# A change to a kernel

A Trainium2 kernel in Tile. Each change is traced through the code before it is run; then its result is given, and at the end why.

## The inputs

The reference program's inputs, by name, type and shape:

~~~text
x: float32 [4, 64, 64, 256]
L0_conv_in_w: float32 [256, 256]
L0_conv_in_b: float32 [256]
L0_conv_out_w: float32 [256, 256]
L0_conv_out_b: float32 [256]
L0_conv_off_w: float32 [256, 144]
L0_conv_off_b: float32 [144]
L0_conv_mask_w: float32 [256, 72]
L0_conv_mask_b: float32 [72]
L0_conv_dw_k: float32 [256, 1, 3, 3]
L0_conv_bn_g: float32 [256]
L0_conv_bn_b: float32 [256]
L0_conv_bn_m: float32 [256]
L0_conv_bn_v: float32 [256]
L1_attn_Wt: float32 [256, 32]
L1_attn_Wx: float32 [32, 256]
L1_attn_bh: float32 [32]
L1_attn_Wa: float32 [32, 1]
L1_attn_ba: float32 [1]
L1_ffn_attention_mask: float32 [8, 1, 1, 4096]
L1_ffn_wr: float32 [256, 1]
L1_ffn_br: float32 [1]
L1_ffn_w1: float32 [256, 1024]
L1_ffn_b1: float32 [1024]
L1_ffn_w2: float32 [1024, 256]
L1_ffn_b2: float32 [256]
~~~

## The kernel

This version passes the check below. Parts that the changes do not touch are left out, as marked.

~~~python
import functools
from contextlib import ExitStack, contextmanager
from types import SimpleNamespace
import concourse.bass as bass
import concourse.tile as tile
from concourse import mybir
from concourse._compat import with_exitstack
from concourse.masks import make_identity
F32 = mybir.dt.float32
R32 = mybir.dt.float32r
I32 = mybir.dt.int32
AF = mybir.ActivationFunctionType
ALU = mybir.AluOpType
AX = mybir.AxisListType
PSUM = bass.MemoryType.PSUM
P = 128
NB, H, W, C = 4, 64, 64, 256
L = H * W
NT = L // P
CC = C // P
G, K2 = 8, 9
GP = G * K2
CG = C // G
GH = G // CC
PITCH = 66
NPOS = (H + 4) * PITCH + 4
SLAB = 8
WIN = 5
QX, QY = 16, 8
WX, WY = QX + WIN - 1, QY + WIN - 1
HALF = WX // 2 * WY
RUN = ((WIN - 1) * WY + WIN) * G
SLOTS = 4
STEPS = 7 * (H // QY) * (W // QX) + 12
LEAD = 2
U = 32
QB = 512
NQ = L // QB
PVB = 8
KC = 128
REACH = 40.0
KH = 2048
FF = 1024
NSEL = L // 2 - 1
NSORT = L // 2
@with_exitstack
def layers_kernel(ctx: ExitStack, tc: tile.TileContext, a, out: bass.AP):
# ... lines 48 to 52 left out
    def scratch(name, shape, dtype=F32):
        return [nc.dram_tensor(f"{name}{n}", shape, dtype, kind="Internal").ap() for n in range(NB)]
# ... lines 55 to 58 left out
    band_d = [nc.dram_tensor(f"band{i}", [P, 2 * HALF * G], F32, kind="Internal").ap() for i in range(SLOTS)]
# ... lines 60 to 66 left out
    const = ctx.enter_context(tc.tile_pool(name="const", bufs=1))
    def load_const(pool, name, shape, src):
        t = pool.tile(shape, F32, name=name)
        nc.sync.dma_start(out=t, in_=src)
        return t
    def load_columns(pool, name, src):
        n = src.shape[0] // P
        return load_const(pool, name, [P, n, 1], src.rearrange("(k p o) -> p k o", p=P, o=1))
    def load_rows(pool, name, src):
        return load_const(pool, name, [P, src.shape[0]], src.partition_broadcast(P))
    ident = const.tile([P, P], F32, name="ident")
    make_identity(nc, ident)
    eps5 = const.tile([P, 1], F32, name="eps5")
    nc.vector.memset(eps5, 1e-5)
    one_c = const.tile([P, 1], F32, name="one_c")
    nc.vector.memset(one_c, 1.0)
    large = const.tile([P, NB], I32, name="large")
    wide = const.tile([1, NB], I32, name="wide")
    omax = const.tile([P, NB, NT], F32, name="omax")
    tmv = const.tile([P, NT, 2], F32, name="tmv")
    wr = load_rows(const, "wr", a["L1_ffn_wr"].rearrange("d o -> (d o)"))
    br = load_rows(const, "br", a["L1_ffn_br"])
    txy = const.tile([P, 2, GP], F32, name="txy")
    gi = const.tile([P, GP], F32, name="gi")
    with tc.tile_pool(name="iot", bufs=1) as iot:
        it = iot.tile([P, 3, GP], I32, name="it")
# ... lines 93 to 97 left out
    def inv_std(pool, var, n, tag):
        r = pool.tile([P, n], F32, tag=tag, name=tag)
        nc.scalar.activation(r, var, AF.Sqrt, bias=eps5)
        nc.vector.reciprocal(r, r)
        return r
    cb = ctx.enter_context(tc.tile_pool(name="cb", bufs=1))
# ... lines 104 to 106 left out
    wqk = cb.tile([P, CC, 4, U], F32, name="wqk")
    bqk = cb.tile([P, 1], F32, name="bqk")
    wa2 = cb.tile([P, 1], F32, name="wa2")
# ... lines 110 to 118 left out
    top = cb.tile([P, 1], F32, name="top")
    nshift = cb.tile([P, 1], F32, name="nshift")
# ... lines 121 to 124 left out
    sel = cb.tile([P, 2, P], F32, name="sel")
    csel = cb.tile([P, 2], F32, name="csel")
    with tc.tile_pool(name="selp", bufs=1) as sp, tc.tile_pool(name="ps_c", bufs=2, space=PSUM) as ps_c:
        wxr = load_const(sp, "wxr", [U, C], a["L1_attn_Wx"])
        for k in range(CC):
            px = ps_c.tile([P, U], F32, tag="pw", name="px")
# ... lines 131 to 134 left out
        ip = sp.tile([P, 2], I32, name="ip")
        fp = sp.tile([P, 2], F32, name="fp")
# ... lines 137 to 140 left out
        grp = sp.tile([P, 4], F32, name="grp")
        bit = sp.tile([P, P], I32, name="bit")
        bitf = sp.tile([P, P], F32, name="bitf")
        acc = sp.tile([P, P], F32, name="acc")
        for blk, (size, first, count) in enumerate(((5, 0, 4), (6, 20, 2))):
# ... lines 146 to 166 left out
            pc = ps_c.tile([P, 1], F32, tag="pw", name="pc")
# ... lines 168 to 174 left out
    below = cb.tile([P, P], F32, name="below")
# ... lines 176 to 179 left out
    ones = cb.tile([P, P], F32, name="ones")
    nc.vector.memset(ones, 1.0)
    tok = cb.tile([P, NT, 2], F32, name="tok")
    slotr = cb.tile([P, P], F32, name="slotr")
    spare = cb.tile([P, 1], F32, name="spare")
    part = cb.tile([P, 1], I32, name="part")
    nibble = cb.tile([P, 15], I32, name="nibble")
    nc.gpsimd.iota(nibble, pattern=[[1, 15]], base=1, channel_multiplier=0)
    with tc.tile_pool(name="iot2", bufs=1) as iot:
        it = iot.tile([P, NT], I32, name="it2")
# ... lines 190 to 192 left out
        it3 = iot.tile([P, P], I32, name="it3")
# ... lines 194 to 198 left out
    def rows(i):
        return slice(i * P, (i + 1) * P)
    S = SimpleNamespace(gather=True, hold=False, fills=None, left=0, tables=[], listing=True)
    @contextmanager
    def scope(*pools):
        with ExitStack() as st:
            for name, bufs, psum in pools:
                kw = {"space": PSUM} if psum else {}
                setattr(S, name, st.enter_context(tc.tile_pool(name=name, bufs=bufs, **kw)))
            yield
            for name, _, _ in pools:
                delattr(S, name)
    keep = tc.keep_in_program_order
    in_order = mybir.DependencyInfo(mybir.DependencyClass.Sync, mybir.DependencyReason.DATA)
    class Pinned:
        def __init__(self, engine):
            self.engine = engine
        def __getattr__(self, name):
            op = getattr(self.engine, name)
            return lambda *args, **kw: keep(op(*args, **kw))
    pinned = Pinned(nc.vector)
    def offsets_and_weights(images, slab):
# ... lines 221 to 223 left out
        inb2 = ca.tile([P, C], F32, name="inb2")
        inbl = ca.tile([P, C], F32, name="inbl")
        inside = ca.tile([P, PITCH + P + 1], F32, name="inside")
# ... lines 227 to 235 left out
        def by_offset(dst, both, masks):
            for o in range(2):
                nc.vector.tensor_copy(
                    dst[:, o * GP : (o + 1) * GP].rearrange("p (s g) -> p s g", g=G),
                    both.rearrange("p (g s o) -> p o s g", s=K2, o=2)[:, o],
                )
            nc.vector.tensor_copy(
                dst[:, 2 * GP :].rearrange("p (s g) -> p s g", g=G), masks.rearrange("p (g s) -> p s g", s=K2)
            )
        womr = S.a_ld.tile([P, CC, 3 * GP], F32, tag="xt", name="womr")
        nc.sync.dma_start(out=womr[:, :, : 2 * GP], in_=a["L0_conv_off_w"].rearrange("(k p) f -> p k f", p=P))
        nc.sync.dma_start(out=womr[:, :, 2 * GP :], in_=a["L0_conv_mask_w"].rearrange("(k p) f -> p k f", p=P))
        wom = ca.tile([P, CC, 3 * GP], F32, name="wom")
        for k in range(CC):
            by_offset(wom[:, k], womr[:, k, : 2 * GP], womr[:, k, 2 * GP :])
        ombr = S.a_ld.tile([P, 3 * GP], F32, tag="xt", name="ombr")
        nc.sync.dma_start(out=ombr[:, : 2 * GP], in_=a["L0_conv_off_b"].partition_broadcast(P))
        nc.sync.dma_start(out=ombr[:, 2 * GP :], in_=a["L0_conv_mask_b"].partition_broadcast(P))
        omb = ca.tile([P, 1, 3 * GP], F32, name="omb")
# ... lines 255 to 262 left out
        bnsh = ca.tile([P, CC], F32, name="bnsh")
        nc.vector.tensor_mul(bnsh, bns, bnm.rearrange("p k o -> p (k o)"))
        nc.vector.tensor_sub(bnsh, bnb.rearrange("p k o -> p (k o)"), bnsh)
        gavg = ca.tile([P, P // 8, 8], F32, name="gavg")
# ... lines 267 to 272 left out
        w5b = [ca.tile([P, slab, WIN, WY * G], F32, name=f"w5{i}") for i in range(2)]
        for w5 in w5b:
            nc.gpsimd.memset(w5, 0.0)
        diag = ca.tile([P, CC, K2, P], F32, name="diag")
# ... lines 277 to 279 left out
        def front(n):
            xn = S.a_xn.tile([P, CC, PITCH, PITCH], F32, tag="xn", name="xn")
# ... lines 282 to 286 left out
            st = S.a_sm.tile([P, CC, 8, 6], F32, tag="st", name="st")
            mv = S.a_sm.tile([P, CC, 2], F32, tag="mv", name="mv")
            gm = S.a_sm.tile([P, CC], F32, tag="gm", name="gm")
            gv = S.a_sm.tile([P, CC], F32, tag="gv", name="gv")
            gavgf = gavg.rearrange("p a b -> p (a b)")
            xts, ptfs, pgs = {}, {}, []
            def load(s):
                xts[s] = S.a_ld.tile([P, 4, C], F32, tag="xt", name="xt")
                nc.sync.dma_start(
                    out=xts[s], in_=x_d[n, s * 512 : (s + 1) * 512].rearrange("(t p) c -> p t c", p=P)
                )
            def turned(s):
# ... lines 299 to 303 left out
                for k in range(CC):
                    pt = S.a_t.tile([P, 4, P], F32, tag="pt", name="pt")
# ... lines 306 to 315 left out
            def counted(s):
                for k, ptf in enumerate(ptfs.pop(s)):
                    vec.bn_stats(st[:, k, s, :], ptf)
            def of_group(src):
                pgs.append(S.a_t.tile([P, CC], F32, tag="pt", name="pg"))
                pe.matmul(pgs[-1], gavgf, src, start=True, stop=True)
            def means():
                for k in range(CC):
                    vec.bn_aggr(mv[:, k, :], st[:, k].rearrange("p s f -> p (s f)"))
            def variances():
                vec.tensor_copy(gm, pgs[0])
                vec.tensor_sub(gv, mv[:, :, 0], gm)
                vec.tensor_mul(gv, gv, gv)
                vec.tensor_add(gv, gv, mv[:, :, 1])
            def normalised():
                gr = inv_std(S.a_sm, pgs[1], CC, "gr")
                vec.scalar_tensor_tensor(gm, gm, -1.0, gr, ALU.mult, ALU.mult)
                for k in range(CC):
                    inner = xn[:, k, 1 : 1 + H, 1 : 1 + W]
                    nc.scalar.activation(
                        inner, inner, AF.Identity, bias=gm[:, k : k + 1], scale=gr[:, k : k + 1]
                    )
# ... lines 338 to 349 left out
        for s, (one, two, three, four) in front(images[0]).items():
            for step in (one, three, two, four):
                step()
        def image(at):
# ... lines 354 to 356 left out
            def projection(s):
                for i in range(8 * s, 8 * s + 8 + s // 3):
# ... lines 359 to 361 left out
                    pm = S.a_m.tile([P, C], F32, tag="pm", name="pm")
# ... lines 363 to 369 left out
                    xt = S.a_ld.tile([P, C], F32, tag="xt1", name="xt1", bufs=3)
# ... lines 371 to 378 left out
            def pairs(i):
                q0 = LEAD + 2 * PITCH + i * P
                x2 = S.a_ld.tile([P, 2, C], F32, tag="x2", name="x2", bufs=3)
                nc.sync.dma_start(
                    out=x2.rearrange("p c e -> p (c e)"),
                    in_=bass.AP(xt_d[n].tensor, xt_d[n].offset + q0 * C, [[C, P], [1, 2 * C]]),
                )
                tb = S.a_ld.tile([P, G, 2, CG], F32, tag="tb", name="tb", bufs=2)
                nc.scalar.copy(tb.rearrange("p g c e -> p c g e"), x2.rearrange("p c (g e) -> p c g e", g=G))
                nc.scalar.dma_start(out=tabw[q0 : q0 + P], in_=tb.rearrange("p g c e -> p (g c e)"))
            x1s, raws = {}, {}
            def convolution(s):
                x1 = S.a_wk.tile([P, CC, slab * P], F32, tag="x1", name="x1")
                x1s[s] = x1
                r0 = 2 * slab * s
                for k in range(CC):
# ... lines 395 to 406 left out
                    for o in range(0, slab * P, 512):
                        pc = S.a_m.tile([P, 8, W], F32, tag="pm", name="pc")
# ... lines 409 to 418 left out
            def taps(s):
                x1 = x1s.pop(s)
                raw = S.a_wk.tile([P, slab, 3 * GP], F32, tag="raw", name="raw")
                for t in range(0, slab, 2):
                    po = S.a_m.tile([P, 2, 3 * GP], F32, tag="pm", name="po")
# ... lines 424 to 433 left out
                red = S.a_sm.tile([P, slab, G, 1], F32, tag="red", name="red")
# ... lines 435 to 439 left out
            def window(s):
# ... lines 441 to 448 left out
                hat = S.a_w1p.tile([P, 3, slab, 2 * GP], F32, tag="hat", name="hat")
# ... lines 450 to 460 left out
                for ey in range(3):
                    mxy = S.a_w1p.tile([P, 3, slab, GP], F32, tag="mxy", name="mxy")
# ... lines 463 to 481 left out
        after = {}
# ... lines 483 to 515 left out
    def positions(fl, vec):
        pp = S.ps_m.tile([P, 2, NT], F32, tag="pm", name="pp")
        nc.tensor.matmul(pp[:, 0, :], below, fl, start=True, stop=True)
        nc.tensor.matmul(pp[:, 1, :], ones, fl, start=True, stop=True)
        before = [S.two.tile([P, NT], F32, tag=f"bf{i}", name=f"bf{i}") for i in range(2)]
# ... lines 521 to 530 left out
    def list_tokens(n):
        fl = S.two.tile([P, NT], F32, tag="fl", name="fl")
# ... lines 533 to 538 left out
        pl = S.ps_m.tile([P, 2], F32, tag="pm", name="pl")
        for i in range(NT):
            if i % 2 == 0:
                oh = S.sb.tile([P, 2, P], F32, tag="oh", name="oh")
# ... lines 543 to 547 left out
        ls = S.two.tile([P, 2], F32, tag="ls", name="ls")
        nc.vector.tensor_copy(ls, pl)
        uf = S.smp.tile([P, 1], F32, tag="uf", name="uf")
# ... lines 551 to 554 left out
    def exact_rows(n, uf, out_rows):
        ui = S.smp.tile([P, 1], I32, tag="ui", name="ui")
        nc.vector.tensor_copy(ui, uf)
        rf = S.smp.tile([P, 1], F32, tag="rf", name="rf")
        nc.vector.tensor_scalar(rf, uf, float(L - 1), None, ALU.min)
        ri = S.smp.tile([P, 4], I32, tag="rii", name="rii")
# ... lines 561 to 565 left out
        hw = S.smp.tile([P, 2], F32, tag="hw", name="hw")
        nc.vector.tensor_copy(hw, ri[:, 2:4])
        rw = S.dn.tile([P, 3 * GP], F32, tag="rw", name="rw")
# ... lines 569 to 572 left out
        xr = S.sb.tile([P, C], F32, tag="xre", name="xre", bufs=1)
# ... lines 574 to 578 left out
        pos = S.dn.tile([P, 2, GP], F32, tag="pos", name="pos")
# ... lines 580 to 585 left out
        ti = S.dn.tile([P, 2, GP], I32, tag="tii", name="tii")
        fl = S.dn.tile([P, 2, GP], F32, tag="flo", name="flo")
        gt = S.dn.tile([P, 2, GP], F32, tag="gtt", name="gtt")
# ... lines 589 to 598 left out
        wg = S.dn.tile([P, GP, 2, 2], F32, tag="wg", name="wg")
# ... lines 600 to 604 left out
        so = S.dn.tile([P, G, CG], F32, tag="so", name="so")
        for g in range(G):
            ga = S.dn.tile([P, K2, 2, 2, CG], F32, tag="ga", name="ga")
# ... lines 608 to 627 left out
        pt = S.ps_m.tile([P, CC, P], F32, tag="pm", name="pso")
# ... lines 629 to 631 left out
        sT = S.dn.tile([P, CC, P], F32, tag="sT", name="sT")
        nc.vector.tensor_copy(sT, pt)
        yield True
        pm = S.ps_m.tile([P, C], F32, tag="pm", name="pme")
        for k in range(CC):
            nc.tensor.matmul(pm, sT[:, k, :], outw[:, k, :], start=(k == 0), stop=(k == CC - 1))
        tt = S.dn.tile([P, C], F32, tag="tte", name="tte")
# ... lines 639 to 641 left out
    def put_rows(n, ui, tt):
        nc.gpsimd.indirect_dma_start(
            out=t_d[n], out_offset=bass.IndirectOffsetOnAxis(ap=ui, axis=0), in_=tt, in_offset=None
        )
    def sample_image(n, deep=1):
        S.left = STEPS
        exact, single, held = [], None, {}
# ... lines 649 to 652 left out
        def at(i):
            ty, tx = divmod(i, W // QX)
            return slice(QY * ty, QY * (ty + 1)), slice(QX * tx, QX * (tx + 1)), QY * ty, QX * tx
        def weights(i):
            ys, xs, _, _ = at(i)
            slot = band_d[i % SLOTS]
            pitch = 2 * HALF * G
            nc.sync.dma_start(
                out=bass.AP(slot.tensor, slot.offset, [[QX * pitch + G, QY], [pitch + WY * G, QX], [1, RUN]]),
                in_=wc_d[n].rearrange("(y x) c -> y x c", x=W)[ys, xs],
            )
            for b in range(2):
                wq = held[i, "w", b] = S.dn.tile([P, HALF * G], F32, tag="wq", name="wq", bufs=3)
                nc.sync.dma_start(out=wq, in_=slot[:, b * HALF * G : (b + 1) * HALF * G])
        def places(i):
            ys, xs, y0, x0 = at(i)
            for b in range(2):
                xw = held[i, "x", b] = S.dn.tile([P, C], F32, tag="xw", name="xw", bufs=4)
                q0 = LEAD + y0 * PITCH + x0 - 1 + b * WX // 2
                nc.sync.dma_start(
                    out=xw[:HALF],
                    in_=bass.AP(xt_d[n].tensor, xt_d[n].offset + q0 * C, [[C, WX // 2], [PITCH * C, WY], [1, C]]),
                )
            xr = held[i, "r"] = S.dn.tile([P, C], F32, tag="xr", name="xr", bufs=2)
            nc.sync.dma_start(out=xr, in_=x_d[n].rearrange("(y x) c -> y x c", x=W)[ys, xs])
            keep(nc.gpsimd.tensor_add(xr, xr, outb))
        def turned(i, f, b):
            pt = S.ps_m.tile([P, 4, P], F32, tag="pm", name="ptq")
            wq = held[i, "w", b].rearrange("p (q g) -> p g q", g=G)
            for g in range(4):
                keep(nc.tensor.transpose(pt[:HALF, g, :], wq[:, 4 * f + g, :], ident))
            def drain():
                wt = held[i, "t", f, b] = S.dn.tile([P, 4 * P], F32, tag="wt", name="wt", bufs=4)
                keep(nc.vector.tensor_copy(wt[:HALF], pt[:HALF].rearrange("p g q -> p (g q)")))
            return drain
        def summed(i, f):
            pm = S.ps_m.tile([P, P], F32, tag="pm", name="pmq")
# ... lines 690 to 697 left out
            def drain():
                if f == 0:
                    held[i, "a"] = S.dn.tile([P, CC, P], F32, tag="ac", name="ac", bufs=2)
                keep(nc.vector.tensor_copy(held[i, "a"][:, f, :], pm))
            return drain
        def sent(i):
            po = S.ps_m.tile([P, C], F32, tag="pm", name="poq")
            ac = held.pop((i, "a"))
            for f in range(CC):
                keep(nc.tensor.matmul(po, ac[:, f, :], outw[:, f, :], start=(f == 0), stop=(f == CC - 1)))
            def drain():
                ys, xs, _, _ = at(i)
                xr = held.pop((i, "r"))
                keep(nc.vector.tensor_add(xr, po, xr))
                nc.sync.dma_start(out=t_d[n][:L].rearrange("(y x) c -> y x c", x=W)[ys, xs], in_=xr)
            return drain
# ... lines 714 to 722 left out
        drains = []
        def fill(op):
            drains.append(op[0](*op[1:]) if op else lambda: None)
        for k, op in enumerate(order):
# ... lines 727 to 750 left out
        S.left = 0
    def sample_any(n):
# ... lines 753 to 755 left out
        ):
            cur = S.two.tile([P, 1], F32, tag="cur", name="cur")
# ... lines 758 to 764 left out
    def normalise(v, mv):
        r = inv_std(S.two, mv[:, :, 1], NT, "lnr")
        for i in range(NT):
            nc.vector.tensor_scalar(
                v[:, i, :C], v[:, i, :C], mv[:, i, 0:1], r[:, i : i + 1], ALU.subtract, ALU.mult
            )
    def row_stats(mv, row, vec=nc.vector):
        st = S.sb.tile([P, 6], F32, tag="st", name="st2")
        vec.bn_stats(st, row)
        vec.bn_aggr(mv, st)
    def load_tokens(v, src):
        for s in range(8):
            nc.sync.dma_start(
                out=v[:, 4 * s : 4 * s + 4, :C],
                in_=src[s * 512 : (s + 1) * 512].rearrange("(t p) c -> p t c", p=P),
            )
    def transpose4(dst, src, vec=nc.vector):
        pt = S.ps_d.tile([P, CC, 512], F32, tag="d", name="ptt")
        for k in range(CC):
            for t in range(4):
                nc.tensor.transpose(pt[:, k, t * P : (t + 1) * P], src[:, t, k * P : (k + 1) * P], ident)
        vec.tensor_copy(dst, pt)
    def attention_prep(n, v, vec):
# ... lines 788 to 790 left out
        mv = S.two.tile([P, NT, 2], F32, tag="mv", name="mv1")
# ... lines 792 to 796 left out
        nm = S.two.tile([P, NT], F32, tag="lnm", name="lnm")
# ... lines 798 to 801 left out
        least = S.two.tile([P, 8], F32, tag="least", name="least")
        pqs, mms, pks = {}, {}, {}
        def units(s):
            vT = S.rp.tile([P, CC, 512], F32, tag="r", name="vT")
            transpose4(vT, v[:, 4 * s : 4 * s + 4, :], vec)
            pqs[s] = S.ps_n.tile([P, 512], F32, tag="n", name="pq")
            for k in range(CC):
                nc.tensor.matmul(
                    pqs[s], wqk[:, k].rearrange("p j u -> p (j u)"), vT[:, k, :],
                    start=(k == 0), stop=(k == CC - 1),
                )
        def below_zero(s):
            mms[s] = S.sb.tile([P, 512], F32, tag="mm", name="mm", bufs=1)
            vec.tensor_scalar(mms[s], pqs.pop(s), bqk, 0.0, ALU.add, ALU.min)
        def feature(pk, name):
            full = S.rp.tile([P, 2, 512], F32, tag="r", name=f"{name}l")
            high = S.rp.tile([P, 2, 512], F32, tag="r", name=f"{name}h")
            S.tables.append(nc.scalar.activation(full, pk, AF.Exp))
            S.tables.append(nc.scalar.activation(high.bitcast(R32), pk, AF.Exp))
            return full, high
        def put(five, six, t, o):
            for blk, dsts in enumerate((five, six)):
                for dst in dsts:
                    nc.scalar.dma_start(out=dst[:, o], in_=t[:, blk, :])
        def products(s):
            mm = mms.pop(s)
            for which, half in (("k", slice(2 * U, 4 * U)), ("q", slice(0, 2 * U))):
                pk = S.ps_d.tile([P, 2, 512], F32, tag="d", name="pk")
                for blk in range(2):
                    nc.tensor.matmul(pk[:, blk, :], sel[half, blk, :], mm[half], start=True, stop=True)
                pks[s, which] = pk
                fes[s, which] = feature(pk, which)
        k5, k6 = (d[n].rearrange("(h s) g c -> h (s g) c", h=3) for d in (k5_d, k6_d))
        q5, q6, n5, n6 = (d[n].rearrange("(h s) g c -> h (s g) c", h=2) for d in (q5_d, q6_d, n5_d, n6_d))
        def halves(s):
# ... lines 837 to 842 left out
            nl = S.rp.tile([P, 2, 512], F32, tag="r", name="nl")
            nh = S.rp.tile([P, 2, 512], F32, tag="r", name="nh")
# ... lines 845 to 851 left out
        def rests(s):
            o = slice(s * 512, (s + 1) * 512)
            put((k5[1],), (k6[1],), fes.pop((s, "k"))[0], o)
            put((q5[1],), (q6[1],), fes.pop((s, "q"))[0], o)
            put((n5[1],), (n6[1],), fes.pop((s, "n"))[0], o)
# ... lines 857 to 876 left out
        ls = S.two.tile([P, 1], F32, tag="lsm", name="lsm")
        vec.tensor_reduce(ls, least, AX.X, ALU.min)
        pl = S.ps_n.tile([1, P], F32, tag="n", name="plm")
        nc.tensor.matmul(pl, ls, ident, start=True, stop=True)
        lo = S.two.tile([1, 2], F32, tag="lo", name="lo")
# ... lines 882 to 886 left out
    def attention(n, v, beside):
        load = keep(nc.scalar.preload_act_table_set("natural_log_exp_and_others"))
        for ins in S.tables[-24:]:
            tc.add_manual_dep(load.ins, ins.ins.name, in_order, reason="table of functions")
        S.tables.clear()
        qs, ks = {}, {}
        def slot():
            return S.qp.tile([P, 512], F32, tag="q", name="qf")
        def queries(q, which, pair):
            o = slice(q * QB, (q + 1) * QB)
            for g in (2 * pair - 2, 2 * pair - 1):
                t = qs[q, which, g] = slot()
                if pair < 3:
                    for half in range(2):
                        nc.sync.dma_start(
                            out=t[2 * U * half : 2 * U * (half + 1)], in_=(q5_d, n5_d)[which][n][:, g, o]
                        )
                else:
                    nc.sync.dma_start(out=t, in_=(q6_d, n6_d)[which][n][:, g - 4, o])
        def keys(b):
# ... lines 907 to 909 left out
            kf = S.kp.tile([P, 8, KC], F32, tag="kf", name="kf")
# ... lines 911 to 920 left out
        def product(dst, b, which, g):
            moving = qs[b // NT, which, g].bitcast(R32)
            blocks = (g,) if g < 4 else (g, g + 2)
            for i, blk in enumerate(blocks):
                keep(nc.tensor.matmul(
                    dst, ks[b][:, blk, :].bitcast(R32), moving, start=(i == 0), stop=(i == len(blocks) - 1)
                ))
        def below_line(b, pair):
            d = S.ps_d.tile([P, 2, 512], F32, tag="d", name="d")
            for j in range(2):
                product(d[:, j, :], b, 0, 2 * pair - 2 + j)
            if pair == 3 and b % NT == NT - 1 and b + 1 < nb:
                for which, p in ((0, 3), (1, 1), (1, 2)):
                    queries(b // NT + 1, which, p)
            return d
        def above_line(b, pair, j):
            nn = S.ps_n.tile([P, 512], F32, tag="n", name="nn")
            product(nn, b, 1, 2 * pair - 2 + j)
            if pair == 3 and j == 1 and b % NT == NT - 1 and b + 1 < nb:
                queries(b // NT + 1, 1, 3)
            return nn
        def quotient(r, nn, j):
            keep(nc.vector.tensor_tensor(r[:, j, :], nn, r[:, j, :], ALU.mult))
        ets, acc, pend, due, rest, late = {}, {}, [], [], [], [0]
        def weigh(b):
            keep(nc.scalar.activation(ets[b], ets[b], AF.Exp))
            if b % PVB == PVB - 1:
                pend.extend((b - PVB + 1, j, h) for j in range(4) for h in range(4))
        def gather_values():
            if not pend:
                return
            b0, j, h = pend.pop(0)
            q, k0 = divmod(b0, NT)
            if h == 0:
                pv_t = S.ps_v.tile([P, C + 1], F32, tag="pv", name="pv")
                acc["pv"] = pv_t
            pv = acc["pv"]
            hp = PVB // 4
            for i in range(h * hp, (h + 1) * hp):
                keep(nc.tensor.matmul(
                    pv, ets[b0 + i][:, rows(j)], v[:, k0 + i, :], start=(i == 0), stop=(i == PVB - 1)
                ))
            if h == 3:
                due.append((q, k0, j, pv))
        def hand_over():
            if not due:
                if rest:
                    if len(rest) == late[0]:
                        late[0] -= 1
                    rest.pop(0)()
                return
            q, k0, j, pv = due.pop(0)
            if j == 0 and k0 == 0:
                ac_t = S.ap.tile([P, 4, C + 1], F32, tag="acv", name="acv")
                acc["sum"] = ac_t
            ac = acc["sum"]
            if k0 == 0:
                keep(nc.vector.tensor_copy(ac[:, j, :], pv))
            else:
                keep(nc.vector.tensor_add(ac[:, j, :], ac[:, j, :], pv))
            if k0 == NT - PVB:
                i = 4 * q + j
                tr = S.sb.tile([P, C], F32, tag="tr", name="tr", bufs=4)
                nc.sync.dma_start(out=tr, in_=t_d[n][rows(i)])
                t2 = S.sb.tile([P, C], F32, tag="tt", name="t2", bufs=4)
                def divide():
                    es = S.sb.tile([P, 1], F32, tag="es", name="es")
                    keep(nc.vector.reciprocal(es, ac[:, j, C:]))
                    keep(nc.vector.scalar_tensor_tensor(t2, ac[:, j, :C], es, tr, ALU.mult, ALU.add))
                    nc.sync.dma_start(out=t2_d[n][rows(i)], in_=t2)
                rest.insert(len(rest) - late[0], divide)
                rest.append(lambda: row_stats(tmv[:, i, :], t2, pinned))
                late[0] += 1
        nb = NQ * NT
        for which, p in ((0, 2), (0, 1), (0, 3), (1, 1), (1, 2), (1, 3)):
            queries(0, which, p)
        for b in range(2):
            keys(b)
        second = 0.0
        rs, ds, ns = {}, {}, {}
        def emit(op, b):
            nonlocal second
            p = int(op[1]) if op[1:2].isdigit() else 0
            if op[0] == "D":
                ds[b, p] = below_line(b, p)
            elif op[0] == "N":
                ns[b, op] = above_line(b, p, "ab".index(op[2]))
            elif op[0] == "L":
                rs[b, p] = S.rp.tile([P, 2, 512], F32, tag="r", name="r")
                keep(nc.scalar.activation(rs[b, p], ds.pop((b, p)), AF.Ln))
            elif op[0] == "E":
                keep(nc.scalar.activation(rs[b, p], rs[b, p], AF.Exp, scale=-1.0))
            elif op[0] == "m":
                quotient(rs[b, p], ns.pop((b, "N" + op[1:])), "ab".index(op[2]))
            elif op == "s12":
                keep(nc.gpsimd.tensor_tensor(rs[b, 1], rs[b, 1], rs[b, 2], ALU.add))
            elif op == "s3a":
                keep(nc.gpsimd.tensor_tensor(rs[b, 1][:, 0], rs[b, 1][:, 0], rs[b, 3][:, 0], ALU.add))
            elif op == "s3b":
                keep(nc.vector.tensor_add(rs[b, 1][:, 1], rs[b, 1][:, 1], rs[b, 3][:, 1]))
            elif op == "sum":
                et = S.ep.tile([P, 512], F32, tag="et", name="et")
                keep(nc.vector.tensor_add(et, rs[b, 1][:, 0], rs[b, 1][:, 1]))
                ets[b] = et
            elif op == "W":
                weigh(b)
            elif op[0] == "V":
                gather_values()
            elif op == "out":
                hand_over()
            elif op == "side":
                emit("fill", b)
                for side in beside:
                    next(side, None)
            elif op == "fill":
                while S.fills:
                    S.fills.pop(0)()
            elif op == "again":
                second += max(S.left / max(nb - 6 - b, 1) - 1, 0)
                if second >= 1:
                    second = min(second - 1, 1)
                    emit("side", b)
        order = [
            [("L2", 0), ("L1", 0), ("E2", 0), ("E1", 0), ("L3", 0), ("E3", 0), ("W", 2)],
            [("N1a", 1), ("D2", 0), ("N1b", 1), ("Va", 3), ("N2a", 1), ("D1", 0), ("N2b", 1), ("N3a", 1), ("Vb", 3),
             ("D3", 0), ("N3b", 1), ("fill", 0)],
            [("m1a", 1), ("m1b", 1), ("m2a", 1), ("side", 0), ("s3b", 2), ("again", 1), ("m2b", 1), ("sum", 2),
             ("m3a", 1), ("m3b", 1), ("out", 3)],
            [("s12", 1), ("s3a", 1)],
        ]
        needs = {
            "L": ["D{p}"], "E": ["L{p}"], "m": ["E{p}", "N{p}{h}"], "s12": ["m1a", "m1b", "m2a", "m2b"],
            "s3a": ["s12", "m3a"], "s3b": ["s12", "m3b"], "sum": ["s3a", "s3b"], "W": ["sum"], "V": ["W"],
            "out": ["Vb"], "fill": ["side"],
        }
        rings = {
            "D": (2, lambda op, b: [("L" + op[1], b)]),
            "N": (2, lambda op, b: [("m" + op[1:], b)]),
            "L": (6, lambda op, b: [{"1": ("sum", b), "2": ("s12", b), "3": ("s3b", b)}[op[1]]]),
        }
        used = {k: [] for k in rings}
        lanes = [[] for _ in order]
        done = set()
        def ready(op, b):
            p = op[1:2]
            for need in needs.get(op, needs.get(op[0], [])):
                if (need.format(p=p, h=op[2:]), b) not in done:
                    return False
            if op == "Va" and b and ("out", b - 1) not in done:
                return False
            if op[0] in rings and len(used[op[0]]) >= rings[op[0]][0]:
                size, ends = rings[op[0]]
                return all(end in done for end in ends(*used[op[0]][-size]))
            return True
        S.fills = []
        for step in range(nb + 4):
            if step < nb and step % NT == NT // 2 and step // NT + 1 < NQ:
                queries(step // NT + 1, 0, 2)
                queries(step // NT + 1, 0, 1)
            keys(step + 2)
            for lane, ops in zip(lanes, order):
                lane.extend((op, step - lag) for op, lag in ops if 0 <= step - lag < nb)
            while True:
                went = False
                for lane in lanes:
                    while lane and ready(*lane[0]):
                        op, b = lane.pop(0)
                        emit(op, b)
                        done.add((op, b))
                        if op[0] in rings:
                            used[op[0]].append((op, b))
                        went = True
                if not went:
                    break
        assert not any(lanes)
        while pend or due or rest:
            hand_over()
            for _ in range(4):
                gather_values()
        emit("fill", nb)
        S.fills = None
        for side in beside:
            for _ in side:
                pass
    def attention_any(n):
        num = nc.values_load(wide[0:1, n : n + 1], min_val=0, max_val=2)
        with tc.If(num > 0), scope(
            ("one", 1, 0), ("two", 2, 0), ("sb", 2, 0), ("thp", 4, 0), ("ps_a", 1, 1), ("ps_d", 1, 1), ("ps_m", 2, 1)
        ):
            wt4 = S.one.tile([P, CC, 4, U], F32, name="wt4")
            wx4 = S.one.tile([P, CC, 4, U], F32, name="wx4")
            bh4 = S.one.tile([P, 1], F32, name="bh4")
            wa4 = S.one.tile([P, 1], F32, name="wa4")
# ... lines 1114 to 1119 left out
            wsel = S.one.tile([P, 8, U], F32, name="wsel")
# ... lines 1121 to 1127 left out
            v = S.one.tile([P, NT, C], F32, name="va")
            load_tokens(v, t_d[n])
            mv = S.two.tile([P, NT, 2], F32, tag="mv", name="mva")
# ... lines 1131 to 1133 left out
            kT = S.one.tile([P, L], F32, name="kT")
            for s in range(8):
                vT = S.two.tile([P, CC, 512], F32, tag="vT", name="vTa")
                transpose4(vT, v[:, 4 * s : 4 * s + 4, :])
                pk = S.ps_m.tile([P, 512], F32, tag="pm", name="pka")
# ... lines 1139 to 1144 left out
            al = S.one.tile([P, L], F32, name="al")
            cur = S.one.tile([P, 1], F32, name="cura")
            nc.vector.tensor_copy(cur, part)
            with tc.For_i(0, NT, 1):
                ui = S.two.tile([P, 1], I32, tag="uia", name="uia")
                nc.vector.tensor_copy(ui, cur)
                nc.vector.tensor_scalar(cur, cur, float(P), None, ALU.add)
                tr = S.sb.tile([P, C], F32, tag="tra", name="tra")
# ... lines 1153 to 1155 left out
                m1 = S.two.tile([P, 2], F32, tag="m1", name="m1")
                row_stats(m1, tr)
                r1 = inv_std(S.two, m1[:, 1:2], 1, "r1")
                vq = S.sb.tile([P, C], F32, tag="vq", name="vq")
                nc.vector.tensor_scalar(vq, tr, m1[:, 0:1], r1, ALU.subtract, ALU.mult)
                pt = S.ps_m.tile([P, CC, P], F32, tag="pm", name="pta")
                for k in range(CC):
                    nc.tensor.transpose(pt[:, k, :], vq[:, rows(k)], ident)
                vqT = S.sb.tile([P, CC, P], F32, tag="vqT", name="vqT")
                nc.vector.tensor_copy(vqT, pt)
                pq = S.ps_m.tile([P, P], F32, tag="pm", name="pqa")
# ... lines 1167 to 1171 left out
                qb = S.sb.tile([P, U], F32, tag="qb", name="qb")
# ... lines 1173 to 1176 left out
                mx = S.sb.tile([P, 8], F32, tag="mx", name="mx")
                for h in range(L // KH):
                    pa = [S.ps_a.tile([P, 512], F32, tag=f"pa{c}", name=f"pa{c}") for c in range(4)]
                    for s in range(8):
                        for cg in range(4):
                            q = 8 * cg + s
                            th = S.thp.tile([P, KH], F32, tag="th", name="th")
# ... lines 1184 to 1197 left out
                nm = S.sb.tile([P, 1], F32, tag="nm", name="nm")
                nc.vector.tensor_reduce(nm, mx, AX.X, ALU.max, negate=True)
                es = S.sb.tile([P, 1], F32, tag="es", name="esa")
                nc.scalar.activation(al, al, AF.Exp, bias=nm, accum_out=es)
                nc.vector.reciprocal(es, es)
                pv = S.ps_a.tile([P, C], F32, tag="pa0", name="pva")
                for b in range(8):
                    pt = S.ps_m.tile([P, 4, P], F32, tag="pm", name="pe")
                    for c in range(4):
                        nc.tensor.transpose(pt[:, c, :], al[:, rows(4 * b + c)], ident)
                    eT = S.sb.tile([P, 4, P], F32, tag="eT", name="eT")
# ... lines 1209 to 1214 left out
                t2 = S.sb.tile([P, C], F32, tag="t2a", name="t2a")
# ... lines 1216 to 1222 left out
    def kth_largest(wa, vec):
        junk = S.one.tile([P, 15, NT], F32, name="kjunk")
        def total(part, n):
            pc = S.ps_m.tile([P, n], F32, tag="pm", name="pcn")
            nc.tensor.matmul(pc, ones, part, start=True, stop=True)
            return pc
        part = S.two.tile([P, 15], F32, tag="kp", name="kpart")
        vec.tensor_scalar(junk[:, 0, :], wa, 0.0, None, ALU.is_ge, ALU.add, accum_out=part[:, 0:1])
        sg = S.one.tile([P, 3], F32, name="ksg")
# ... lines 1232 to 1234 left out
        x = S.one.tile([P, 1, NT], F32, name="kx")
        vec.tensor_scalar(x[:, 0, :], wa, sg[:, 2:3], None, ALU.mult)
        th = S.one.tile([P, 1], I32, name="kth")
        vec.memset(th, 0)
        for shift in range(28, -1, -4):
            m = 7 if shift == 28 else 15
            cand = S.two.tile([P, 15, 1], I32, tag="kc", name="kcand")
# ... lines 1242 to 1246 left out
            part = S.two.tile([P, 15], F32, tag="kp", name="kpart")
            vec.tensor_reduce(part[:, :m], junk[:, :m], AX.X, ALU.add)
            fl = S.two.tile([P, 15], F32, tag="kf", name="kflag")
            dg = S.two.tile([P, 1], F32, tag="kd", name="kdigit")
# ... lines 1251 to 1253 left out
            di = S.two.tile([P, 1], I32, tag="ki", name="kdi")
# ... lines 1255 to 1257 left out
        res = S.one.tile([P, 1], F32, name="kres")
        vec.tensor_scalar(res, th.bitcast(F32), sg[:, 2:3], None, ALU.mult)
        return res
    def feed_forward(n, vec):
        v = S.one.tile([P, NT, C + 4], F32, tag="big", name="v2")
# ... lines 1263 to 1267 left out
        tdot = S.one.tile([P, NT], F32, name="tdot")
        for i in range(NT):
            pr = S.sb.tile([P, C], F32, tag="tte", name="pr")
# ... lines 1271 to 1274 left out
        nm = S.one.tile([P, NT], F32, name="nmf")
        vec.scalar_tensor_tensor(nm, tmv[:, :, 0], -1.0, r, ALU.mult, ALU.mult)
        sw = S.one.tile([P, 1], F32, name="sumwr")
        vec.tensor_reduce(sw, wr, AX.X, ALU.add)
        wa = S.one.tile([P, NT], F32, name="wa")
        part2 = S.one.tile([P, NT], F32, name="part2")
# ... lines 1281 to 1283 left out
        r1 = S.one.tile([P, NT], F32, name="r1f")
# ... lines 1285 to 1287 left out
        th = yield from kth_largest(wa, vec)
        gt = S.one.tile([P, NT], F32, name="gtf")
        eq = S.one.tile([P, NT], F32, name="eqf")
        cg = S.one.tile([P, 1], F32, name="cgf")
        vec.tensor_scalar(gt, wa, th, None, ALU.is_gt, ALU.add, accum_out=cg)
        vec.tensor_scalar(eq, wa, th, None, ALU.is_equal)
        pg = S.ps_m.tile([P, 1], F32, tag="pm", name="pgt")
        nc.tensor.matmul(pg, ones, cg, start=True, stop=True)
        need = S.one.tile([P, 1], F32, name="need")
# ... lines 1297 to 1301 left out
        other = S.one.tile([P, NT], F32, name="otherf")
# ... lines 1303 to 1306 left out
        ri = S.one.tile([P, NT], I32, name="rif")
# ... lines 1308 to 1318 left out
        for i in range(NT):
            if i % 2 == 0:
                base = S.sb.tile([P, 2, C], F32, tag="base", name="base", bufs=3)
# ... lines 1322 to 1329 left out
        big = S.one.tile([P, NT * (C + 4)], F32, tag="big", name="big")
        nh, nx, nv = FF // P * 512, 4 * (C + 4), 4 * C
        hT = big[:, :nh].rearrange("p (f q) -> p f q", q=512)
        held = {}
        def chunk(s):
# ... lines 1335 to 1341 left out
            for ins in put:
                tc.add_manual_dep(get.ins, ins.name, in_order, reason="rows in order")
            si = S.two.tile([P, 4], I32, tag="si", name="si")
# ... lines 1345 to 1349 left out
            xT = S.row.tile([P, CC, 512], F32, tag="vT", name="xT")
# ... lines 1351 to 1359 left out
        for s in range(NSORT // 512):
            xs, vs, si, xT = held.pop(s)
            for f in range(FF // P):
                ph = S.ps_m.tile([P, 512], F32, tag="pm", name="ph")
# ... lines 1364 to 1367 left out
            for t in range(4):
                py = S.ps_m.tile([P, C], F32, tag="pm", name="py")
# ... lines 1370 to 1384 left out
    with scope(("one", 1, 0)):
        edge = 2 * (PITCH + 1) * C
        zm = S.one.tile([P, 2 * HALF * G], F32, name="zm")
# ... lines 1388 to 1395 left out
        for slot in band_d:
# ... lines 1397 to 1402 left out
        S.listing = S.gather = False
# ... lines 1404 to 1412 left out
    for n in range(NB):
        with scope(("att", 1, 0), ("smp", 2, 0), ("dn", 1, 0)):
            v = S.att.tile([P, NT, C + 1], F32, name="v")
            sampling = sample_image(n + 1) if n + 1 < NB else iter(())
            S.gather, S.hold = False, True
            with scope(
                ("one", 1, 0), ("two", 2, 0), ("sb", 2, 0), ("row", 2, 0), ("rp", 11, 0),
                ("ps_d", 2, 1), ("ps_n", 1, 1), ("ps_m", 3, 1),
            ):
                main = feed_forward(n - 1, pinned) if n else iter(())
                prep = attention_prep(n, v, pinned)
                if n:
# ... lines 1425 to 1427 left out
                    )
                else:
                    turns = "o" * 10 + "s" + "os" * 24
                for turn in turns:
# ... lines 1432 to 1436 left out
            with scope(
                ("two", 2, 0), ("sb", 2, 0), ("ep", 2 * PVB + 1, 0), ("rp", 6, 0), ("ap", 1, 0), ("qp", 16, 0), ("kp", 4, 0),
# ... lines 1439 to 1442 left out
        if n + 1 < NB:
            sample_any(n + 1)
    with scope(("one", 1, 0), ("two", 2, 0), ("sb", 3, 0), ("row", 2, 0), ("ps_d", 2, 1), ("ps_m", 4, 1)):
        for _ in feed_forward(NB - 1, nc.vector):
            pass
_INS = [
# ... lines 1449 to 1454 left out
_OUTS = [((NB, H, W, C), "float32")]
def kernel(**inputs):
# ... lines 1457 to 1463 left out
    for name in _INS:
        v = _np.ascontiguousarray(inputs[name])
        arrays[f"in_{name}_dram"] = v
        args[name] = nc.dram_tensor(
# ... lines 1468 to 1470 left out
    for i, (shape, dtype) in enumerate(_OUTS):
        dt = _mybir.dt.from_np(_np.dtype(dtype))
        outs.append(nc.dram_tensor(f"out_{i}_dram", shape, dt, kind="ExternalOutput").ap())
# ... lines 1474 to 1478 left out
~~~

## The check

Each version is built for the chip and then run in the instruction-level simulator with its race detector on. The run must end, and the outputs must be finite and agree with the reference within bounds. A version can fail by a data race, a semaphore race, a deadlock, NaN or inf, wrong values, a read of memory that it has not written, or a refusal by the build. The simulator fills memory that was never written with NaN and refuses most reads of bytes that still belong to an earlier tile. Tile gives a tile its slot at its first write; tiles of one tag take their slots in the order in which the code first writes them, while other ready work may be reordered; a deadlock over slots is found when the kernel is built.

## Change 1, to the kernel above

~~~diff
--- before.py
+++ after.py
@@ -1006,7 +1006,7 @@
             elif op[0] == "N":
                 ns[b, op] = above_line(b, p, "ab".index(op[2]))
             elif op[0] == "L":
-                rs[b, p] = S.rp.tile([P, 2, 512], F32, tag="r", name="r")
+                rs[b, p] = S.rp.tile([P, 2, 512], F32, tag=f"r{p}", name=f"r{p}", bufs=3 if p == 1 else 2)
                 keep(nc.scalar.activation(rs[b, p], ds.pop((b, p)), AF.Ln))
             elif op[0] == "E":
                 keep(nc.scalar.activation(rs[b, p], rs[b, p], AF.Exp, scale=-1.0))
@@ -1020,7 +1020,7 @@
                 keep(nc.vector.tensor_add(rs[b, 1][:, 1], rs[b, 1][:, 1], rs[b, 3][:, 1]))
             elif op == "sum":
                 et = S.ep.tile([P, 512], F32, tag="et", name="et")
-                keep(nc.vector.tensor_add(et, rs[b, 1][:, 0], rs[b, 1][:, 1]))
+                keep(nc.gpsimd.tensor_tensor(et, rs[b, 1][:, 0], rs[b, 1][:, 1], ALU.add))
                 ets[b] = et
             elif op == "W":
                 weigh(b)
@@ -1035,18 +1035,12 @@
             elif op == "fill":
                 while S.fills:
                     S.fills.pop(0)()
-            elif op == "again":
-                second += max(S.left / max(nb - 6 - b, 1) - 1, 0)
-                if second >= 1:
-                    second = min(second - 1, 1)
-                    emit("side", b)
         order = [
-            [("L2", 0), ("L1", 0), ("E2", 0), ("E1", 0), ("L3", 0), ("E3", 0), ("W", 2)],
-            [("N1a", 1), ("D2", 0), ("N1b", 1), ("Va", 3), ("N2a", 1), ("D1", 0), ("N2b", 1), ("N3a", 1), ("Vb", 3),
-             ("D3", 0), ("N3b", 1), ("fill", 0)],
-            [("m1a", 1), ("m1b", 1), ("m2a", 1), ("side", 0), ("s3b", 2), ("again", 1), ("m2b", 1), ("sum", 2),
-             ("m3a", 1), ("m3b", 1), ("out", 3)],
-            [("s12", 1), ("s3a", 1)],
+            [("L1", 1), ("L2", 1), ("E1", 1), ("E2", 1), ("L3", 1), ("W", 3), ("E3", 1)],
+            [("N1a", 1), ("N1b", 1), ("D3", 1), ("Va", 4), ("N2a", 1), ("D1", 0), ("N2b", 1), ("Vb", 4), ("N3a", 1),
+             ("D2", 0), ("N3b", 1), ("fill", 0)],
+            [("m1a", 1), ("m1b", 1), ("m2a", 1), ("m2b", 1), ("m3a", 1), ("m3b", 1), ("out", 4), ("side", 0), ("s3b", 1)],
+            [("s12", 1), ("s3a", 1), ("sum", 1)],
         ]
         needs = {
             "L": ["D{p}"], "E": ["L{p}"], "m": ["E{p}", "N{p}{h}"], "s12": ["m1a", "m1b", "m2a", "m2b"],
@@ -1056,24 +1050,28 @@
         rings = {
             "D": (2, lambda op, b: [("L" + op[1], b)]),
             "N": (2, lambda op, b: [("m" + op[1:], b)]),
-            "L": (6, lambda op, b: [{"1": ("sum", b), "2": ("s12", b), "3": ("s3b", b)}[op[1]]]),
+            "L1": (3, lambda op, b: [("sum", b)]),
+            "L2": (2, lambda op, b: [("s12", b)]),
+            "L3": (2, lambda op, b: [("s3a", b), ("s3b", b)]),
         }
         used = {k: [] for k in rings}
         lanes = [[] for _ in order]
         done = set()
+        def ring(op):
+            return op if op in rings else op[0]
         def ready(op, b):
             p = op[1:2]
-            for need in needs.get(op, needs.get(op[0], [])):
+            for need in needs.get(op) or needs.get(op[0], []):
                 if (need.format(p=p, h=op[2:]), b) not in done:
                     return False
             if op == "Va" and b and ("out", b - 1) not in done:
                 return False
-            if op[0] in rings and len(used[op[0]]) >= rings[op[0]][0]:
-                size, ends = rings[op[0]]
-                return all(end in done for end in ends(*used[op[0]][-size]))
+            if ring(op) in rings and len(used[ring(op)]) >= rings[ring(op)][0]:
+                size, ends = rings[ring(op)]
+                return all(end in done for end in ends(*used[ring(op)][-size]))
             return True
         S.fills = []
-        for step in range(nb + 4):
+        for step in range(nb + 5):
             if step < nb and step % NT == NT // 2 and step // NT + 1 < NQ:
                 queries(step // NT + 1, 0, 2)
                 queries(step // NT + 1, 0, 1)
@@ -1087,8 +1085,8 @@
                         op, b = lane.pop(0)
                         emit(op, b)
                         done.add((op, b))
-                        if op[0] in rings:
-                            used[op[0]].append((op, b))
+                        if ring(op) in rings:
+                            used[ring(op)].append((op, b))
                         went = True
                 if not went:
                     break
@@ -1435,7 +1433,7 @@
                         pass
             S.gather, S.hold = True, False
             with scope(
-                ("two", 2, 0), ("sb", 2, 0), ("ep", 2 * PVB + 1, 0), ("rp", 6, 0), ("ap", 1, 0), ("qp", 16, 0), ("kp", 4, 0),
+                ("two", 2, 0), ("sb", 2, 0), ("ep", 2 * PVB + 1, 0), ("rp", 1, 0), ("ap", 1, 0), ("qp", 16, 0), ("kp", 4, 0),
                 ("ps_d", 2, 1), ("ps_n", 2, 1), ("ps_v", 1, 1), ("ps_m", 1, 1),
             ):
                 attention(n, v, [sampling])
~~~

### Trace

1. Hunks in order.
 - "L" op: one ring of six `r` tiles becomes `r1` with 3 bufs and `r2`, `r3` with 2 each; each tile is 2*512*4 = 4096 bytes per partition in pool `rp`.
 - "sum": the add into `et` (pool `ep`, tag `et`) goes from the vector to the gpsimd queue.
 - `order`: "again" is removed. Scalar ops L/E move to lag 1 and W to lag 3. D3 goes to lag 1, V to lag 4, out to lag 4, s3b to lag 1. "sum" goes to the gpsimd lane at lag 1.
 - `rings`: L is split into L1, L2, L3; `ring(op)` is added; the `needs` lookup now uses `or`.
 - The loop runs `nb + 5` steps.
 - `rp` default bufs goes from 6 to 1.

2. Gpsimd add. `et`, `rs[b, 1][:, 0]` and `rs[b, 1][:, 1]` are all SBUF F32 tiles of shape [P, 512]. GpSimd is barred from PSUM, and none is used here. "sum" needs s3a and s3b of the same b. Both complete the halves it reads, and Tile tracks those dependencies. Legal.

3. Space. `rp` grows from 24 to 28 KiB in the attention scope. Large printed items are: v 32,896 bytes, ep 17*2048 = 34,816, qp 32,768, kp 4*4096 = 16,384, rp 28,672, ap 4112, tr and tt 8192. The `dn` tags wq 11,520, xw 4096, xr 2048, wt 8192 and ac 2048 make 27,904. The printed `dn` tags of `exact_rows` (rw, pos, tii, flo, gtt, wg, so, ga, sT, tte) add 12,000. That is 197,744 bytes before const, cb and small tiles, against about 208 KiB = 212,992. Parts of const, cb, `list_tokens` and `exact_rows` are left out, so the total cannot be formed. This remains an open risk of a build refusal.

4. Does the first trip drain? nb = 8*32 = 256. Step 0 emits D1(0), D2(0), side(0), fill(0). Step 1, pass one:
 - scalar: L1(0), L2(0), E1(0), E2(0), stopping at L3(0) for want of D3(0);
 - PE: N1a(0), N1b(0), then D3(0), since `used["D"][-2]` is D1(0) and L1(0) is done. N2a(0) stops on m1a(0);
 - vector: m1a(0), m1b(0).

 Pass two: L3(0), E3(0); N2a(0), D1(1), N2b(0); m2a, m2b; s12. Pass three: N3a, D2(1), N3b; m3a, m3b, side(1), s3b; s3a, sum. Everything drains and no lane carries work over. The python assert has no cause here.

5. The r rings. L1(b) at step b+1 takes the slot of L1(b-3), whose sum ran at step b-2. L2(b) follows s12(b-2); L3(b) follows s3a(b-2) and s3b(b-2). These are the last readers of each tile: s12 reads r2, the s3 pair reads r3, sum reads r1. Closed by the three new ring entries.

6. Keys. keys(s+2) reuses the slot of ks[s-2] among four. Its last readers are D3(s-2) and N3b(s-2), both emitted at step s-1. Queries: the two midpoint calls bring the live count to 12+4 = 16. At step 32, D3(31) asks for six tiles, after every D read of q block 0 has been emitted (D1(31), D2(31) at step 31, and D3(31) itself just before). N3b(31) asks for two more once N1a and N1b of 31 are done. D3(32) comes at step 33, after its load. No trouble there.

7. Value products. `ps_v` has one buffer, and `pv_t` is made when `h == 0`. Each pv needs four `gather_values` calls before `due.append`, and the drain is `hand_over`, run by "out". With two calls per step, a group must start on a Va for h == 3 to fall on a Vb, directly ahead of "out". The guard covers only Va: `if op == "Va" and b and ("out", b - 1) not in done`. On which call does the first group start now?

8. Step 10. Lane 0 holds L1(9), L2(9), E1(9), E2(9), L3(9), W(7), E3(9). Lane 1 holds N1a(9), N1b(9), D3(9), Va(6), N2a(9), D1(10), N2b(9), Vb(6), N3a(9), and so on. Pass one: lane 0 stops at L3(9). Lane 1 emits N1a, N1b, D3(9) and Va(6) with `pend` empty, then stops at N2a. Lane 2 emits m1a, m1b. Pass two: lane 0 emits L3(9), then W(7). Since 7 % 8 == 7, `pend` gets 16 entries. Lane 1 then emits N2a, D1(10), N2b, and Vb(6), whose need W(6) is done. `gather_values` pops (0, 0, 0). The first group therefore starts on a Vb.
 In the old order W stood after E3, which needed D3, and D3 stood after Vb. So W(7) came after that step's Vb and the group began on Va.

9. Following on. Step 11: Va(7) is h=1 and Vb(7) is h=2; out(7) finds `due` empty. Step 12: Va(8) is h=3 and appends pv for j=0 to `due`. Vb(8) pops (0, 1, 0), so h is 0 and a second pv tile is made and written. out(8) needs Vb(8), so `nc.vector.tensor_copy(ac[:, j, :], pv)` for the first pv is emitted later.

10. Does the late copy only delay things, or close a cycle? The second pv's matmul needs the only `pv` slot, which is released after all accessors of the first pv, that copy included. The copy is under `keep` on the vector queue, behind m3a(8) and m3b(8), which are also kept (lane 2 has m3a, m3b, out). m3a(8) reads the PSUM tile of N3a(8). N3a(8)'s matmuls are kept on PE behind those of Vb(8), as lane 1 has Vb before N3a. So Vb(8) waits for copy, copy for m3a(8), m3a(8) for N3a(8), and N3a(8) for Vb(8). Every edge is a slot release, a data dependency or a kept order, so other ready work cannot break it. The PSUM banks are 4 (`ps_d`) + 2 + 1 + 1 = 8, so there is no second pv slot.

11. Remaining places. The last trip: W(255) at step 258, V and out(255) at step 259, inside 261 steps. With "again" removed, the closing `for side in beside` loop still exhausts the side calls. `second` is still defined for `nonlocal`. For et, 17 slots hold two groups of eight plus one. The earlier sum and later V tighten this, but the cycle at b=8 is met first, while few et tiles exist.

12. Weighing. The pv cycle is certain in image 0's attention, and slot deadlocks are found at build time. The SBUF total is the only rival, and it rests on unseen lines. Expected: the build reports a deadlock over the single pv slot.

Verdict before the run: it deadlocks (chance of passing: 4 in 100).

### Result

The version deadlocked.

~~~text
DeadlockException: Deadlock detected!
Tile xr_9844 (needed by I-9845, InstDMACopy from kernel.py::677) is waiting for a slot of tag 'xr' (without tag= or offset=, a tile's tag is its name) of pool 'dn' (bufs=2); all of that tag's slots are held by xr_8886, xr_9367.
Tile ga_10119 (needed by I-10122, InstDMACopy from kernel.py::610) is waiting for a slot of tag 'ga' (without tag= or offset=, a tile's tag is its name) of pool 'dn' (bufs=1); all of that tag's slots are held by ga_9164.
Tile qf_11058 (needed by I-11059, InstDMACopy from kernel.py::905) is waiting for a slot of tag 'q' of pool 'qp' (bufs=16); all of that tag's slots are held by qf_8829, qf_8832, qf_8835, qf_8838, qf_8841, qf_8843, qf_8845, qf_8848, qf_8851, qf_8854, qf_8857, qf_8859, qf_9924, qf_9927, qf_9930, qf_9933.
Tile tr_13706 (needed by I-13707, InstDMACopy from kernel.py::984) is waiting for a slot of tag 'tr' (without tag= or offset=, a tile's tag is its name) of pool 'sb' (bufs=4); all of that tag's slots are held by tr_11400, tr_11550, tr_11699, tr_11840.
Tile xw_10337 (needed by I-10338, InstDMACopy from kernel.py::672) is waiting for a slot of tag 'xw' (without tag= or offset=, a tile's tag is its name) of pool 'dn' (bufs=4); all of that tag's slots are held by xw_9363, xw_9365, xw_9840, xw_9842.
Tile wq_9913 (needed by I-9914, InstDMACopy from kernel.py::666) is waiting for a slot of tag 'wq' (without tag= or offset=, a tile's tag is its name) of pool 'dn' (bufs=3); all of that tag's slots are held by wq_9435, wq_9437, wq_9911.
Tile kf_9720 (needed by I-9721, InstDMACopy from kernel.py::912) is waiting for a slot of tag 'kf' (without tag= or offset=, a tile's tag is its name) of pool 'kp' (bufs=4); all of that tag's slots are held by kf_9448, kf_9512, kf_9579, kf_9651.
Tile pv_9686 (needed by I-9687, InstMatmult from kernel.py::960) is waiting for a slot of tag 'pv' (without tag= or offset=, a tile's tag is its name) of pool 'ps_v' (bufs=1); all of that tag's slots are held by pv_9545.
[cut]
~~~

## Trying a fix

Steps 8 to 10 found it: pv_9686, wanted by matmul I-9687 at line 960, is the second group's tile, opened by Vb(8); pv_9545, holding the only slot, is the first, whose copy is emitted by out(8). W(7) must follow Vb(6), so groups open on Va.

~~~diff
--- before.py
+++ after.py
@@ -1065,4 +1065,6 @@
                 if (need.format(p=p, h=op[2:]), b) not in done:
                     return False
+            if op == "W" and b and ("Vb", b - 1) not in done:
+                return False
             if op == "Va" and b and ("out", b - 1) not in done:
                 return False
~~~

W(7) now fills the list after Vb(6), so Va(7) opens a group, Vb(8) ends it and out(8) copies it before Va(9). Vb(s-4) needs neither W(s-3) nor E3(s-1), so each step still drains. The 17 et slots suffice: et 17 comes at step 18, and et 0 is last read at step 17. The SBUF total and the side work in unprinted lines remain risks, but smaller ones. Chance of passing: 79 in 100.

The patched version passed the check.

The run confirms that holding W back cures the fault for the check: no deadlock, and outputs within bounds. It does not test the new rings by themselves, and the patched version was not run on a chip. Each lane keeps its own order, so none of the change is given up. The guard holds every W after W(0), though only every eighth fills `pend`.

## Why change 1 failed

With the ops in this order, the single `pv` slot requires each group of four `gather_values` calls in the emission loop to end on a Vb, directly ahead of the "out" that copies and frees it. That rule comes from the code's one slot and its kept orders. Before the change nothing stated it: it held only because W stood after E3, which needed D3, which stood after Vb. The new guard in `ready` states it.

On a chip. The build stops while the instructions are being ordered, so no program exists and nothing reaches a chip.

The trace in hindsight. Steps 8 and 9 hold and decided it.

Step 10 is false where it says "N3a(8)'s matmuls are kept on PE behind those of Vb(8)", and so in the chain that ends with "N3a(8) for Vb(8)". N3a(8) was emitted at step 9, ahead of Vb(8). V and out have lag 4, N3 and m3 lag 1, so the ops between Vb(8) and out(8) at step 12 include N3a(11), m3a(11) and m3b(11). The copy is behind m3a(8) too, but the edge that closes the cycle comes from m3a(11). The cycle stands with 11.

The sum of 197,744 bytes in step 3 recounts. Its open doubt over space is settled: the patched version keeps the same pools and tags, and it passed. The new `r` rings and the gpsimd "sum" stand there too.

To carry over. When a software-pipelined order is reshuffled, replay the emission loop to the first trip where the producer of a work list fills it, and check that the op that frees a single-slot tile is not kept behind work that waits for the call that opens the next group.
